# A change to a kernel

A Trainium2 kernel in raw Bass. Each change is traced through the code before it is run; then its result is given, and at the end why.

## The inputs

From the reference program:

~~~python
kernel_name = 'mk_early_fusion_d1_tok_img1024_r4_8daf4b'
~~~

The reference program's inputs, by name, type and shape:

~~~text
x: float32 [32, 3, 96, 96]
txt: float32 [32, 32, 256]
L0_tok_ln1_g: float32 [768]
L0_tok_ln1_b: float32 [768]
L0_tok_W_proj: float32 [768, 256]
L0_tok_b_proj: float32 [256]
L0_tok_ln2_g: float32 [256]
L0_tok_ln2_b: float32 [256]
L0_tok_cls_token: float32 [1, 1, 256]
L0_tok_pos_emb: float32 [1, 37, 256]
L0_attn_q_w: float32 [16, 64, 256]
L0_attn_q_b: float32 [16, 1, 64]
L0_attn_k_w: float32 [16, 64, 256]
L0_attn_k_b: float32 [16, 1, 64]
L0_attn_v_w: float32 [16, 64, 256]
L0_attn_v_b: float32 [16, 1, 64]
L0_attn_l_w: float32 [256, 1024]
L0_attn_l_b: float32 [1, 256]
L0_ffn_w_g: float32 [256, 8]
L0_ffn_c_fc: float32 [8, 256, 1024]
L0_ffn_c_proj: float32 [8, 1024, 256]
~~~

## The kernel

This version passes the check below. Parts that the changes do not touch are left out, as marked.

~~~python
from contextlib import ExitStack
import concourse.bass as bass
from concourse import mybir
F32 = mybir.dt.float32
F32R = mybir.dt.float32r
BF16 = mybir.dt.bfloat16
I32 = mybir.dt.int32
U32 = mybir.dt.uint32
ALU = mybir.AluOpType
ACT = mybir.ActivationFunctionType
AX = mybir.AxisListType.X
BATCH, SEQ, D = 32, 69, 256
NPATCH, NTXT, PD = 36, 32, 768
HEADS, HD = 16, 64
NEXP, FF, TOPK = 8, 1024, 2
TOKENS = BATCH * SEQ
CAP = TOPK * 5 * TOKENS // (4 * NEXP)
CAP += CAP % 2
EPS = 1e-5
SCALE = HD ** -0.5
KD = D // 128
KP = PD // 128
KF = FF // 128
PAIRS = HEADS // 2
PT = BATCH * NPATCH // 128
PIECE = 3 * HEADS * HD // 6
A_LN = 3
PBUF = 5
WARM = 8
BPG = 4
GROUPS = BATCH // BPG
GT = BPG * SEQ
TPG = 3
TR = GT // TPG
TILES = GROUPS * TPG
NQKV = 3 * PAIRS
START = [*range(8), *range(16, 20), *range(8, 16), *range(20, NQKV)]
UNITS = 2 * BPG
UH = HEADS // 2
UP = UH // 2
ROW = D + 1 + NEXP
XT = 6
XR = -(-CAP // (2 * XT)) * 2
SIZES = [min(XR, CAP - t * XR) for t in range(XT)]
HALVES = ((0, XT // 2 * XR), (XT // 2 * XR, CAP))
CHOICES = TOPK * NEXP
PARTS = 2
SPOTS = NEXP * PARTS * XT
PICKS = 11
PLACED = 4
SPREAD = 4
FOUND = 4
FAR = 1 << 15
# ... lines 54 to 73 left out
POS_RUNS = runs(0, 1 + NPATCH)
PATCH_RUNS = [patch_runs(p) for p in range(PT)]
def moved(p, last):
    return 16 * sum(len(PATCH_RUNS[i]) for i in range(p, last + 1, 4))
TEXT_RUNS = runs(1 + NPATCH, NTXT)
class Step:
    def __init__(self, i, k=None, span=1):
        self.i, self.k, self.span = i, k, span
    def of(self, f):
        if self.k is None:
            return f(self.i)
        return self.k * (f(self.i + self.span) - f(self.i)) + f(self.i)
def sweep(eng, body, n, head, tail, span):
    for i in range(head):
        body(Step(i))
    with eng.Fori(0, (n - head - tail) // span) as k:
        for i in range(head, head + span):
            body(Step(i, k, span))
    for i in range(n - tail, n):
        body(Step(i))
def wait(eng, sem, step, f):
    assert step.k is None or f(step.i) >= 0
    if step.k is not None or f(step.i) > 0:
        eng.wait_ge(sem, step.of(f))
def wait_apart(eng, sem, step, f):
    wait(eng, sem, step, f)
    if step.k is not None:
        eng.nop(nofuse=True)
def bank_uses():
    order = [("xt", 0, c) for c in range(KD)] + [("qkv", 0, c) for c in START]
    for g in range(GROUPS + 1):
        for u in range(UNITS):
            order += group_uses(g, u)
    order += [("table", GROUPS - 1, 0)]
    return {use: (n % 2, n // 2 + 1) for n, use in enumerate(order)}
def qkv_of(u):
    first = (0, 0, 5, 8, 12, 15, 19, 22, NQKV)
    return range(first[u], first[u + 1])
def group_uses(g, u):
    uses = []
    if g >= 1:
        uses += {0: [("proj", g - 1, c) for c in range(KD)],
                 2: [("ytr", g - 1, 0), ("ytr", g - 1, 1)],
                 4: [("x2t", g - 1, c) for c in range(KD)],
                 5: [("logit", g - 1, 0)],
                 7: [("rank", g - 1, 0)]}.get(u, [])
    if g >= 2 and u == 1:
        uses += [("table", g - 2, 0)]
    if g + 1 < GROUPS:
        if u == 0:
            uses += [("xt", g + 1, c) for c in range(KD)]
        uses += [("qkv", g + 1, c) for c in qkv_of(u)]
    return uses
def program(nc, patches, txt, ln1_g, ln1_b, w_proj, b_proj, ln2_g, ln2_b, cls, pos,
            w_qkv, b_qkv, w_l, b_l, w_g, c_fc, c_proj, ident_in, id_parts, out):
    USE = bank_uses()
    x2_dram = nc.dram_tensor("token_rows", (TOKENS, ROW), F32, kind="Internal").ap()
    ctx = ExitStack()
    with ctx:
        def sb(name, shape, dt=F32, stack=ctx):
            return stack.enter_context(nc.sbuf_tensor(name, shape, dt))
        def sem(name):
            return ctx.enter_context(nc.semaphore(name))
        pair = [ctx.enter_context(nc.psum_tensor(f"pair{i}", [128, 2, 512], F32)) for i in range(2)]
        shared = [ctx.enter_context(nc.psum_tensor(f"shared{i}", [128, 512], F32)) for i in range(2)]
        vt_ps = ctx.enter_context(nc.psum_tensor("vt_ps", [128, 512], F32))
        ct_ps = ctx.enter_context(nc.psum_tensor("ct_ps", [128, 512], F32))
        ident = sb("ident", [128, 128])
        held = sb("held", [128, TILES * D])
        rows = held[0:TR, :].rearrange("p (t d) -> p t d", d=D)
        xg = [held[0:XR, i * XT * ROW:(i + 1) * XT * ROW].rearrange("p (t n) -> p t n", n=ROW) for i in range(2)]
# ... lines 145 to 191 left out
        qkv = [sb(f"qkv{i}", [128, NQKV, GT], F32, bmem) for i in range(2)]
# ... lines 193 to 265 left out
            sem(n) for n in ("s_zeros", "s_half", "s_masks", "s_n_rs", "s_m_rs"))
        s_a_ln, s_a_std, s_z_rs, s_turned, s_stat, s_pT, s_pT_hi, s_pT_lo, s_z, s_z1, s_z_ln, s_zmul, s_zrow = (
            sem(n) for n in ("s_a_ln", "s_a_std", "s_z_rs", "s_turned", "s_stat", "s_pT", "s_pT_hi", "s_pT_lo", "s_z", "s_z1", "s_z_ln",
                             "s_zmul", "s_zrow"))
        s_wp_hi, s_wp_lo, s_wq_hi, s_wq_lo, s_wq_lo2, s_wl_hi, s_wl_lo, s_gb, s_cs, s_sums = (
            sem(n) for n in ("s_wp_hi", "s_wp_lo", "s_wq_hi", "s_wq_lo", "s_wq_lo2", "s_wl_hi", "s_wl_lo", "s_gb", "s_cs", "s_sums"))
        s_full = [sem(f"s_full{i}") for i in range(2)]
        s_free = [sem(f"s_free{i}") for i in range(2)]
        s_h, s_n_ln, s_xn, s_xT_hi, s_xT_lo = (sem(n) for n in ("s_h", "s_n_ln", "s_xn", "s_xT_hi", "s_xT_lo"))
        s_vt, s_score, s_top, s_sub, s_exp, s_zs, s_zi, s_val, s_ctx, s_c_hi, s_c_lo = (
            sem(n) for n in ("s_vt", "s_score", "s_top", "s_sub", "s_exp", "s_zs", "s_zi", "s_val", "s_ctx", "s_c_hi", "s_c_lo"))
        s_h2, s_h2_out, s_m_ln, s_x2 = (sem(n) for n in ("s_h2", "s_h2_out", "s_m_ln", "s_x2"))
        s_pick, s_place, s_found, s_found_ix, s_chosen, s_rank, s_gap, s_egap, s_prob, s_ids, s_sent = (
            sem(n) for n in ("s_pick", "s_place", "s_found", "s_found_ix", "s_chosen", "s_rank", "s_gap", "s_egap",
# ... lines 280 to 287 left out
        y_banks = [shared[0], shared[1], pair[0][:, 0, :], pair[0][:, 1, :], shared[0], shared[1]]
        def use(kind, step, shift, c):
            bank = USE[(kind, step.i + shift, c)][0]
            return bank, lambda i: USE[(kind, i + shift, c)][1]
        def f32(ap):
            return ap.bitcast(F32)
# ... lines 294 to 296 left out
        def _(sp):
# ... lines 298 to 347 left out
                move_rows(i)
            out_tile = out.rearrange("(t p) d -> p t d", p=TR)
            def stage_b(st):
                g = st.of(lambda i: i)
                wait_apart(sp, s_h2, st, lambda i: i + 1)
                sp.dma_start(out_tile[:, bass.ds(g * TPG, TPG), :], h2[:, :, :]).then_inc(s_h2_out, 16)
            sweep(sp, stage_b, GROUPS, 1, 3, 2)
            def load_fc(e):
                sp.dma_start(raw_fc[:, :, :], c_fc[e].rearrange("o (k p) n -> p (o k) n", p=128)).then_inc(s_fcl, 16)
            def load_pj(e):
                sp.dma_start(raw_pj[:, :, :], c_proj[e].rearrange("o (k p) n -> p (o k) n", p=128)).then_inc(s_pjl, 16)
            bank, n = USE[("logit", GROUPS - 1, 0)]
            sp.wait_ge(s_full[bank], n)
            sp.wait_ge(s_c_lo, UNITS * GROUPS)
            sp.wait_ge(s_free[0], USE[("logit", GROUPS - 1, 0)][1] - 1)
            load_fc(slice(0, 1))
            load_pj(slice(0, 1))
# ... lines 365 to 375 left out
        def _(pool):
# ... lines 377 to 406 left out
            def add_positions(st, shift):
                g = st.of(lambda i: i + shift)
                r = rows[:, g * TPG:(g + 1) * TPG, 0:D] if st.k is None else rows[:, bass.ds(g * TPG, TPG), 0:D]
                pool.tensor_tensor(r, r, pos_sb[:, :, :], ALU.add).then_inc(s_h, 1)
# ... lines 411 to 424 left out
            def rows_here(last):
                for p in range(4):
                    pool.wait_ge(s_rows[p], moved(p, last))
            def root_in(st, shift):
                root(n_rs[:, :], st, s_n_ln, lambda i: 3 * (i + shift + 1), s_n_rs)
# ... lines 430 to 453 left out
            def root_mid(st, shift):
                if st.i + shift >= 1:
                    wait_apart(pool, s_sent, st, lambda i: 16 * (i + shift))
                root(m_rs[:, :], st, s_m_ln, lambda i: 3 * (i + shift + 1), s_m_rs)
                g = st.of(lambda i: i + shift)
                t = slice(g * TPG, (g + 1) * TPG) if st.k is None else bass.ds(g * TPG, TPG)
                pool.tensor_copy(sent[:, :, D:D + 1].bitcast(I32), ids[:, t, :]).then_inc(s_ids, 1)
            def weigh(st, shift):
                def before(n):
                    wait(pool, s_prob, st, lambda i: 6 * (i + shift) + n)
                wait(pool, s_pick, st, lambda i: PICKS * (i + shift + 1))
                pool.tensor_tensor(gap[:, :], best[:, 1, :], best[:, 0, :], ALU.subtract).then_inc(s_gap, 1)
                wait(pool, s_egap, st, lambda i: i + shift + 1)
                pool.tensor_tensor(denom[:, :], e_gap[:, :], minus1[0:TR, :], ALU.subtract).then_inc(s_prob, 1)
                before(1)
                pool.tensor_tensor(prob[:, 0, :], denom[:, :], minus1[0:TR, :], ALU.pow).then_inc(s_prob, 1)
                before(2)
                pool.tensor_tensor(prob[:, 1, :], prob[:, 0, :], e_gap[:, :], ALU.mult).then_inc(s_prob, 1)
                before(3)
                for k in range(TOPK):
                    pool.tensor_tensor(part[:, k, :, :], chosen[:, :, k, :],
                                       prob[:, k, :].unsqueeze(2).broadcast_to([TR, TPG, NEXP]), ALU.mult).then_inc(s_prob, 1)
                before(5)
                pool.tensor_tensor(sent[:, :, D + 1:], part[:, 0, :, :], part[:, 1, :, :], ALU.add).then_inc(s_prob, 1)
            def store_x2(st, shift):
                wait(pool, s_prob, st, lambda i: 6 * (i + shift + 1))
                wait(pool, s_ids, st, lambda i: i + shift + 1)
                wait_apart(pool, s_x2, st, lambda i: i + shift + 1)
                g = st.of(lambda i: i + shift)
                pool.dma_start(x2_tile[:, bass.ds(g * TPG, TPG), :], sent[:, :, :]).then_inc(s_sent, 16)
            def spread(st, shift):
                def before(n):
                    wait(pool, s_spread, st, lambda i: SPREAD * (i + shift) + n)
# ... lines 487 to 498 left out
                if st.i + shift >= 1:
                    bank, nth = use("table", st, shift - 1, 0)
                    wait(pool, s_free[bank], st, nth)
                pool.tensor_tensor(in_spot[:, :, :, :],
                                   chosen[:, :, :, :].rearrange("p t k e -> p (t k) e").unsqueeze(3)
                                   .broadcast_to([TR, TPG * TOPK, NEXP, PARTS * XT]),
                                   tile_id[:, :, :, :].rearrange("p c n s -> p c (n s)").unsqueeze(2)
                                   .broadcast_to([TR, TPG * TOPK, NEXP, PARTS * XT]), ALU.mult).then_inc(s_spread, 1)
            def stage_b(st):
                if st.i + 1 < GROUPS:
                    root_in(st, 1)
                if st.i + 2 < GROUPS:
                    add_positions(st, 2)
                if st.i >= 1:
                    root_mid(st, -1)
                    weigh(st, -1)
                    store_x2(st, -1)
                    spread(st, -1)
                if st.i == 0:
                    pool.wait_ge(s_masks, 13)
                    pool.wait_ge(s_parts, 16)
                if st.i == GROUPS - 1:
                    pool.wait_ge(s_h2, GROUPS - 3)
                    for i in range(2):
                        pool.memset(xg[i][:, :, :], 0.0).then_inc(s_zeros, 1)
            rows_here(2)
            add_positions(Step(0), 1)
            rows_here(PT - 1)
            sweep(pool, stage_b, GROUPS, 2, 2, 2)
            root_mid(Step(GROUPS), -1)
            weigh(Step(GROUPS), -1)
            store_x2(Step(GROUPS), -1)
            spread(Step(GROUPS), -1)
            def fetch(st, shift):
                p = (st.i + shift) % 2
# ... lines 534 to 557 left out
        def _(act):
# ... lines 559 to 597 left out
            def put_qkv(st, shift, c):
                bank, nth = use("qkv", st, shift, c)
                wait(act, s_full[bank], st, nth)
                act.activation(qkv[(st.i + shift) % 2][:, c, :], shared[bank][:, 0:GT], ACT.Identity,
                               bias=bq_sb[:, c:c + 1]).then_inc(s_free[bank], 1)
            def put_xT(st, shift):
                for c in range(KD):
                    bank, nth = use("xt", st, shift, c)
                    wait(act, s_full[bank], st, nth)
                    act.activation(xT_hi[:, c, :], shared[bank][:, 0:GT], ACT.Copy).then_inc(s_xT_hi, 1)
            def put_exp(st, u):
                n = lambda i: UNITS * i + u + 1
                wait(act, s_sub, st, lambda i: n(i) + 1)
                e = expo[(u + 1) % 2][:, :, :]
                act.activation(e, e, ACT.Exp, scale=SCALE).then_inc(s_exp, 1)
            def put_ctx(st, u):
                wait(act, s_ctx, st, lambda i: UNITS * i + u + 1)
                act.activation(ctx_hi[:, UP * (u % 2):UP * (u % 2 + 1), SEQ * (u // 2):SEQ * (u // 2 + 1)],
                               ct_ps[:, 0:UP * SEQ].rearrange("p (k n) -> p k n", k=UP), ACT.Copy)\
                    .then_inc(s_c_hi, 1)
            def put_y(st, shift):
                for c in range(KD):
                    bank, nth = use("proj", st, shift, c)
                    wait(act, s_full[bank], st, nth)
                    act.activation(yT[:, c, :], shared[bank][:, 0:GT], ACT.Identity,
                                   bias=bl_sb[:, c:c + 1]).then_inc(s_free[bank], 1)
            def put_gap(st, shift):
                wait(act, s_gap, st, lambda i: i + shift + 1)
                act.activation(e_gap[:, :], gap[:, :], ACT.Exp).then_inc(s_egap, 1)
            def put_x2T(st, shift):
                for c in range(KD):
                    bank, nth = use("x2t", st, shift, c)
                    wait(act, s_full[bank], st, nth)
                    act.activation(x2T[:, c, :], shared[bank][:, 0:GT], ACT.Copy).then_inc(s_free[bank], 1)
            act.wait_ge(s_const, 48)
            put_xT(Step(0), 0)
# ... lines 634 to 636 left out
                if n == 11:
                    put_exp(Step(-1), UNITS - 1)
            def stage_b(st):
                more, before = st.i + 1 < GROUPS, st.i >= 1
                for u in range(UNITS):
                    blocks = list(qkv_of(u)) if more else []
                    if u == 4 and before:
                        put_x2T(st, -1)
                    ahead = 3 if u == 1 else 2
                    for c in blocks[:-1][:ahead]:
                        put_qkv(st, 1, c)
                    if u == 0 and before:
                        put_y(st, -1)
                    if u == 0 and more:
                        put_xT(st, 1)
                    if u == UNITS - 1:
                        put_ctx(st, u)
                    if more or u + 1 < UNITS:
                        put_exp(st, u)
                    for c in blocks[:-1][ahead:]:
                        put_qkv(st, 1, c)
                    if u < UNITS - 1:
                        put_ctx(st, u)
                    for c in blocks[-1:]:
                        put_qkv(st, 1, c)
                    if u == 7 and before:
                        put_gap(st, -1)
            sweep(act, stage_b, GROUPS, 2, 2, 2)
            put_y(Step(GROUPS), -1)
            put_x2T(Step(GROUPS), -1)
            put_gap(Step(GROUPS), -1)
            def split_fc(st, shift, q):
                wait(act, s_fcl, st, lambda i: 16 * (i + shift + 1))
                wait(act, s_mid, st, lambda i: KF * (i + shift))
                w = slice(q * FF // 4, (q + 1) * FF // 4)
# ... lines 672 to 702 left out
        def _(dve):
# ... lines 704 to 742 left out
            def norm_in(st, shift):
                src = rows_of(st, shift)
                wait(dve, s_h, st, lambda i: i + shift + 1)
                for t in range(TPG):
                    stats = dve.bn_stats(n_stat[:, t, :], src[t])
                stats.then_inc(s_n_ln, 1)
                wait_apart(dve, s_n_ln, st, lambda i: 3 * (i + shift) + 1)
                for t in range(TPG):
                    stats = dve.bn_aggr(n_mv[:, t, :], n_stat[:, t, :])
                stats.then_inc(s_n_ln, 1)
                wait(dve, s_n_ln, st, lambda i: 3 * (i + shift) + 2)
                dve.tensor_scalar(n_rs[:, :], n_mv[:, :, 1], EPS, None, ALU.add).then_inc(s_n_ln, 1)
            def low_wl(h):
                dve.wait_ge(s_wl_hi, h + 1)
                w = slice(h * PAIRS // 2, (h + 1) * PAIRS // 2)
                dve.tensor_tensor(wl_lo[:, w, :], wl_raw[:, w, :], f32(wl_hi[:, w, :]), ALU.subtract).then_inc(s_wl_lo, 1)
            def norm_in_end(st, shift):
                src = rows_of(st, shift)
                wait(dve, s_n_rs, st, lambda i: i + shift + 1)
                for t in range(TPG):
                    done = dve.tensor_scalar(xn[:, t, :], src[t], n_mv[:, t, 0:1], n_rs[:, t:t + 1],
                                             ALU.subtract, ALU.mult)
                done.then_inc(s_xn, 1)
# ... lines 766 to 792 left out
            low_wl(0)
            def low_xT(st, shift):
                for c in range(KD):
                    bank, nth = use("xt", st, shift, c)
                    wait(dve, s_xT_hi, st, lambda i: KD * (i + shift) + c + 1)
                    dve.tensor_tensor(xT_lo[:, c, :], shared[bank][:, 0:GT], f32(xT_hi[:, c, :]), ALU.subtract)\
                        .then_inc(s_xT_lo, 1)
                    dve.wait_ge(s_xT_lo, st.of(lambda i: KD * (i + shift) + c + 1))
                    dve.sem_inc(s_free[bank], 1)
            def take_max(st, u):
                sc = pair[u % 2][0:SEQ, :, 0:UP * SEQ].rearrange("s e (q k) -> s e q k", k=SEQ)
                tp = top[:, :].rearrange("s (e q) -> s e q", e=2)
                ex = expo[u % 2][:, :, :].rearrange("s (e q) k -> s e q k", e=2)
                wait(dve, s_score, st, lambda i: UNITS * i + u + 1)
                dve.tensor_reduce(tp, sc, AX, ALU.max).then_inc(s_top, 1)
                wait(dve, s_top, st, lambda i: UNITS * i + u + 1)
                wait(dve, s_ctx, st, lambda i: UNITS * i + u - 1)
                dve.tensor_tensor(ex, sc, tp.unsqueeze(3).broadcast_to([SEQ, 2, UP, SEQ]), ALU.subtract)\
                    .then_inc(s_sub, 1)
            def weigh_values(st, u):
                wait(dve, s_exp, st, lambda i: UNITS * i + u + 1)
                dve.tensor_reduce(zsum[:, :], expo[u % 2][:, :, :], AX, ALU.add).then_inc(s_zs, 1)
                wait(dve, s_zs, st, lambda i: UNITS * i + u + 1)
                dve.reciprocal(zinv[:, :], zsum[:, :]).then_inc(s_zi, 1)
                wait(dve, s_zi, st, lambda i: UNITS * i + u + 1)
                wait(dve, s_vt, st, lambda i: UNITS * i + u + 1)
                wait(dve, s_ctx, st, lambda i: UNITS * i + u - 1)
                zi = zinv[:, :].rearrange("s (e q) -> s q e", e=2).unsqueeze(3).broadcast_to([SEQ, UP, 2, HD])
                dve.tensor_tensor(vals[u % 2][:, :, :].rearrange("s (q e) d -> s q e d", e=2),
                                  vt_ps[0:SEQ, :].rearrange("s (q e d) -> s q e d", e=2, d=HD), zi, ALU.mult)\
                    .then_inc(s_val, 1)
            def low_ctx(st, u):
                at = (slice(None), slice(UP * (u % 2), UP * (u % 2 + 1)), slice(SEQ * (u // 2), SEQ * (u // 2 + 1)))
                wait(dve, s_c_hi, st, lambda i: UNITS * i + u + 1)
                dve.tensor_tensor(ctx_lo[at], ct_ps[:, 0:UP * SEQ].rearrange("p (k n) -> p k n", k=UP),
                                  f32(ctx_hi[at]), ALU.subtract).then_inc(s_c_lo, 1)
            def residual(st, shift):
                g = st.of(lambda i: i + shift)
                parts = ((0, 1), (1, TPG))
                for n, (a, b) in enumerate(parts):
                    bank, nth = use("ytr", st, shift, n)
                    wait(dve, s_full[bank], st, nth)
                    src = rows[:, g * TPG + a:g * TPG + b, 0:D] if st.k is None else rows[:, bass.ds(g * TPG + a, b - a), 0:D]
                    dve.tensor_tensor(h2[:, a:b, :], shared[bank][0:TR, 0:(b - a) * D].rearrange("p (t d) -> p t d", d=D),
                                      src, ALU.add).then_inc(s_free[bank], 1)
            def norm_mid(st, shift):
                for n in range(2):
                    bank, nth = use("ytr", st, shift, n)
                    wait(dve, s_free[bank], st, nth)
                dve.sem_inc(s_h2, 1)
                for t in range(TPG):
                    stats = dve.bn_stats(m_stat[:, t, :], h2[:, t, :])
                stats.then_inc(s_m_ln, 1)
                wait_apart(dve, s_m_ln, st, lambda i: 3 * (i + shift) + 1)
                for t in range(TPG):
                    stats = dve.bn_aggr(m_mv[:, t, :], m_stat[:, t, :])
                stats.then_inc(s_m_ln, 1)
                wait(dve, s_m_ln, st, lambda i: 3 * (i + shift) + 2)
                dve.tensor_scalar(m_rs[:, :], m_mv[:, :, 1], EPS, None, ALU.add).then_inc(s_m_ln, 1)
# ... lines 852 to 857 left out
            def put_logits(st, shift):
                bank, nth = use("logit", st, shift, 0)
                wait(dve, s_h2_out, st, lambda i: 16 * (i + shift + 1))
                wait(dve, s_full[bank], st, nth)
                dve.tensor_copy(logits[:, :, :], shared[bank][0:TR, 0:TPG * NEXP].rearrange("p (t e) -> p t e", e=NEXP))\
                    .then_inc(s_free[bank], 1)
            def pick(st, shift, k):
                at = 6 * k
                src = (logits, rest)[k][:, :, :]
                def before(n):
                    wait(dve, s_pick, st, lambda i: PICKS * (i + shift) + n)
# ... lines 869 to 890 left out
                else:
                    dve.tensor_tensor(chosen_b[:, :, :], chosen[:, :, :, :].rearrange("p t k e -> p t (k e)"),
                                      sign[:, :, :].rearrange("p k e -> p (k e)").unsqueeze(1)
                                      .broadcast_to([TR, TPG, CHOICES]), ALU.mult).then_inc(s_chosen, 1)
            def put_place(st, shift):
                bank, nth = use("rank", st, shift, 0)
                every_choice = [TR, TPG * TOPK, XT + 1]
                def before(n):
                    wait(dve, s_place, st, lambda i: PLACED * (i + shift) + n)
                wait(dve, s_full[bank], st, nth)
                dve.tensor_tensor(rank[:, :, :], shared[bank][0:TR, 0:TPG * CHOICES].rearrange("p (t c) -> p t c", c=CHOICES),
                                  carry[0:TR, :].unsqueeze(1).broadcast_to([TR, TPG, CHOICES]), ALU.add).then_inc(s_rank, 1)
                wait(dve, s_rank, st, lambda i: i + shift + 1)
                dve.tensor_tensor(carry[:, :], carry[:, :], shared[bank][0:XR, TPG * CHOICES:(TPG + 1) * CHOICES], ALU.add)\
                    .then_inc(s_free[bank], 1)
                dve.tensor_tensor(rank[:, :, :], rank[:, :, :], chosen[:, :, :, :].rearrange("p t k e -> p t (k e)"), ALU.mult)\
                    .then_inc(s_place, 1)
                before(1)
                dve.tensor_reduce(place[:, :], rank[:, :, :].rearrange("p t (k e) -> p (t k) e", e=NEXP), AX, ALU.add)\
                    .then_inc(s_place, 1)
                before(2)
                wait(dve, s_spread, st, lambda i: SPREAD * (i + shift))
                dve.tensor_tensor(reached[:, :, :], place[:, :].unsqueeze(2).broadcast_to(every_choice),
                                  begins[:, :].unsqueeze(1).broadcast_to(every_choice), ALU.is_ge).then_inc(s_reach, 1)
                wait(dve, s_reach, st, lambda i: i + shift + 1)
                dve.tensor_reduce(tile_no[:, :], reached[:, :, 0:XT], AX, ALU.add).then_inc(s_place, 1)
                before(3)
                dve.scalar_tensor_tensor(row_no[:, :], tile_no[:, :], -float(XR), place[:, :], ALU.mult, ALU.add)\
                    .then_inc(s_place, 1)
                before(4)
                dve.tensor_tensor(in_row[:, :, :], row_no[:, :].unsqueeze(2).broadcast_to([TR, TPG * TOPK, XR]),
                                  spot[:, :].unsqueeze(1).broadcast_to([TR, TPG * TOPK, XR]), ALU.is_equal).then_inc(s_in_row, 1)
                wait(dve, s_free[bank], st, nth)
            def add_table(st, shift):
                bank, nth = use("table", st, shift, 0)
                wait(dve, s_full[bank], st, nth)
                flat = table[:, :, :, :].rearrange("p c n s -> p (c n s)")
                dve.tensor_tensor(flat, flat, shared[bank][0:XR, 0:TOPK * SPOTS], ALU.add).then_inc(s_free[bank], 1)
            low_xT(Step(0), 0)
            low_wl(1)
            take_max(Step(0), 0)
            def stage_b(st):
                more, before = st.i + 1 < GROUPS, st.i >= 1
                for u in range(UNITS):
                    if u == 0 and st.i == 0:
                        dve.wait_ge(s_masks, 13)
                    if u == 0 and more:
                        norm_in(st, 1)
                    if u == 2 and before:
                        residual(st, -1)
                    weigh_values(st, u)
                    if u == 0 and more:
                        norm_in_end(st, 1)
                    if u == 5 and before:
                        put_logits(st, -1)
                    if u == 1 and st.i >= 2:
                        add_table(st, -2)
                    if u == 7 and before:
                        put_place(st, -1)
                    if u == UNITS - 1:
                        low_ctx(st, u)
                    if u + 1 < UNITS:
                        take_max(st, u + 1)
                    elif more:
                        take_max(Step(st.i + 1, st.k, st.span), 0)
                    if u == 2 and before:
                        norm_mid(st, -1)
                    if u == 3 and before:
                        norm_mid_end(st, -1)
                    if u == 5 and before:
                        pick(st, -1, 0)
                    if u == 6 and before:
                        pick(st, -1, 1)
                    if u == 0 and more:
                        low_xT(st, 1)
                    if u < UNITS - 1:
                        low_ctx(st, u)
            sweep(dve, stage_b, GROUPS, 2, 2, 2)
            last = Step(GROUPS)
            add_table(last, -2)
            residual(last, -1)
            norm_mid(last, -1)
            norm_mid_end(last, -1)
            put_logits(last, -1)
            pick(last, -1, 0)
            pick(last, -1, 1)
# ... lines 977 to 981 left out
            bank, nth = USE[("table", GROUPS - 1, 0)]
            dve.wait_ge(s_free[bank], nth)
            dve.scalar_tensor_tensor(token[:, :, :], table[:, :, 0, :], 128.0, table[:, :, 1, :], ALU.mult, ALU.add)\
                .then_inc(s_found, 1)
# ... lines 986 to 1020 left out
                def put_y(t):
                    wait(dve, s_y, st, lambda i: XT * i + t + 1)
                    n = SIZES[t]
                    w = xg[p][0:n, t, col:col + 1] if st.k is None else xg[p][0:n, t, bass.ds(col, 1)]
                    dve.tensor_scalar(yrow[p][0:n, t, :], y_banks[t][0:n, 0:D], w, None, ALU.mult).then_inc(s_yrow, 1)
# ... lines 1026 to 1053 left out
        def _(pe):
# ... lines 1055 to 1076 left out
            def project(i):
# ... lines 1078 to 1092 left out
                pe.wait_ge(s_stat, i + 1)
                pe.matmul(shared[p][:, 0:D], stat_row[p][:, :], sums[:, :], start=False, stop=True).then_inc(s_z, 1)
            pe.wait_ge(s_ident, 16)
            turn_patches(0)
# ... lines 1097 to 1105 left out
                    warm(WARM)
            def free(st, kind, shift, c):
                bank, nth = use(kind, st, shift, c)
                wait(pe, s_free[bank], st, lambda i: nth(i) - 1)
                return bank
            def taken(st, kind, shift, blocks):
                for bank in range(2):
                    mine = [c for c in blocks if USE[(kind, st.i + shift, c)][0] == bank]
                    if mine:
                        wait(pe, s_free[bank], st, lambda i: USE[(kind, i + shift, mine[-1])][1])
            def ready(st, kind, nxt, shift):
                if use(kind, st, shift, KD - 1)[0] != use(nxt, st, shift, 0)[0]:
                    taken(st, kind, shift, [KD - 1])
            def turn_x(st, shift, blocks=range(KD)):
                wait(pe, s_xn, st, lambda i: i + shift + 1)
                for c in blocks:
                    bank = free(st, "xt", shift, c)
                    for t in range(TPG):
                        done = pe.transpose(shared[bank][:, t * TR:(t + 1) * TR], xn[:, t, c * 128:(c + 1) * 128],
                                            ident[0:TR, 0:TR])
                    done.then_inc(s_full[bank], 1)
            def project_qkv(st, shift, c):
                if c == 0:
                    wait(pe, s_xT_lo, st, lambda i: KD * (i + shift + 1))
                bank = free(st, "qkv", shift, c)
                w = slice(c * 128, (c + 1) * 128)
                three(shared[bank][:, 0:GT], [(wq_hi[:, k, w], wq_lo[:, k, w], xT_hi[:, k, :], xT_lo[:, k, :])
                                              for k in range(KD)]).then_inc(s_full[bank], 1)
            def turn_values(st, u):
                b, h = u // 2, u % 2
                blocks = range(2 * PAIRS + UP * h, 2 * PAIRS + UP * (h + 1))
                taken(st, "qkv", 0, blocks)
                wait(pe, s_val, st, lambda i: UNITS * i + u)
                for q, c in enumerate(blocks):
                    done = pe.transpose(vt_ps[0:SEQ, q * 128:(q + 1) * 128],
                                        qkv[st.i % 2][:, c, b * SEQ:(b + 1) * SEQ], ident[:, :])
                done.then_inc(s_vt, 1)
            def score(st, u):
                b, h = u // 2, u % 2
                s = slice(b * SEQ, (b + 1) * SEQ)
                taken(st, "qkv", 0, range(2 * UP * h, 2 * UP * (h + 1)))
                wait(pe, s_sub, st, lambda i: UNITS * i + u - 1)
                for q in range(UP):
                    for e in range(2):
                        c, r = 2 * (UP * h + q), slice(HD * e, HD * (e + 1))
                        done = pe.matmul(pair[u % 2][0:SEQ, e, q * SEQ:(q + 1) * SEQ], qkv[st.i % 2][r, c + 1, s],
                                         qkv[st.i % 2][r, c, s], start=True, stop=True)
                done.then_inc(s_score, 1)
            def context(st, u):
                wait(pe, s_exp, st, lambda i: UNITS * i + u + 1)
                wait(pe, s_val, st, lambda i: UNITS * i + u + 1)
                wait(pe, s_c_lo, st, lambda i: UNITS * i + u)
                for q in range(UP):
                    for e in range(2):
                        done = pe.matmul(ct_ps[HD * e:HD * (e + 1), q * SEQ:(q + 1) * SEQ], vals[u % 2][:, 2 * q + e, :],
                                         expo[u % 2][:, UP * e + q, :], start=True, stop=True)
                done.then_inc(s_ctx, 1)
            def project_out(st, shift):
                wait(pe, s_c_lo, st, lambda i: UNITS * (i + shift + 1))
                for c in range(KD):
                    bank = free(st, "proj", shift, c)
                    w = slice(c * 128, (c + 1) * 128)
                    three(shared[bank][:, 0:GT], [(wl_hi[:, k, w], wl_lo[:, k, w], ctx_hi[:, k, :], ctx_lo[:, k, :])
                                                  for k in range(PAIRS)]).then_inc(s_full[bank], 1)
            def turn_y(st, shift):
                ready(st, "proj", "ytr", shift)
                for n, tiles in enumerate((range(1), range(1, TPG))):
                    bank = free(st, "ytr", shift, n)
                    for t in tiles:
                        for c in range(KD):
                            at = (t - tiles[0]) * D + c * 128
                            done = pe.transpose(shared[bank][0:TR, at:at + 128], yT[:, c, t * TR:(t + 1) * TR], ident[:, :])
                    done.then_inc(s_full[bank], 1)
            def turn_x2(st, shift):
                wait(pe, s_x2, st, lambda i: i + shift + 1)
                for c in range(KD):
                    bank = free(st, "x2t", shift, c)
                    for t in range(TPG):
                        done = pe.transpose(shared[bank][:, t * TR:(t + 1) * TR], sent[:, t, c * 128:(c + 1) * 128],
                                            ident[0:TR, 0:TR])
                    done.then_inc(s_full[bank], 1)
            def logit(st, shift):
                ready(st, "x2t", "logit", shift)
                bank = free(st, "logit", shift, 0)
                for t in range(TPG):
                    for c in range(KD):
                        done = pe.matmul(shared[bank][0:TR, t * NEXP:(t + 1) * NEXP], x2T[:, c, t * TR:(t + 1) * TR],
                                         wg_sb[:, c, :], start=(c == 0), stop=(c == KD - 1))
                done.then_inc(s_full[bank], 1)
            def count(st, shift):
                wait(pe, s_chosen, st, lambda i: i + shift + 1)
                bank = free(st, "rank", shift, 0)
                for t in range(TPG):
                    for b in range(t + 1):
                        pe.matmul(shared[bank][0:TR, t * CHOICES:(t + 1) * CHOICES], (tri[:, :] if b == t else ones[:, 0:TR]),
                                  chosen_b[:, b, :], start=(b == 0), stop=(b == t))
                for b in range(TPG):
                    done = pe.matmul(shared[bank][0:XR, TPG * CHOICES:(TPG + 1) * CHOICES], ones[:, :],
                                     chosen_b[:, b, :], start=(b == 0), stop=(b == TPG - 1))
                done.then_inc(s_full[bank], 1)
            def tabulate(st, shift):
                wait(pe, s_in_row, st, lambda i: i + shift + 1)
                wait(pe, s_spread, st, lambda i: SPREAD * (i + shift + 1))
                bank = free(st, "table", shift, 0)
                for k in range(TOPK):
                    for t in range(TPG):
                        c = t * TOPK + k
                        done = pe.matmul(shared[bank][0:XR, k * SPOTS:(k + 1) * SPOTS], in_row[:, c, :],
                                         in_spot[:, c, :, :].rearrange("p e s -> p (e s)"), start=(t == 0), stop=(t == TPG - 1))
                done.then_inc(s_full[bank], 1)
            pe.wait_ge(s_z1, PT)
            turn_x(Step(0), 0)
# ... lines 1218 to 1223 left out
            pe.wait_ge(s_const, 48)
            pe.wait_ge(s_wl_lo, 2)
            pe.wait_ge(s_masks, 5)
            def stage_b(st):
                more, before = st.i + 1 < GROUPS, st.i >= 1
                for u in range(UNITS):
                    if u == 2 and before:
                        turn_y(st, -1)
                    turn_values(st, u)
                    if u + 1 < UNITS:
                        score(st, u + 1)
                    elif more:
                        score(Step(st.i + 1, st.k, st.span), 0)
                    if u == 0 and before:
                        project_out(st, -1)
                    if u == 1 and st.i >= 2:
                        tabulate(st, -2)
                    if u == 0 and more:
                        turn_x(st, 1, range(1))
                    if u == 4 and before:
                        turn_x2(st, -1)
                    if u == 5 and before:
                        logit(st, -1)
                    if u == 7 and before:
                        count(st, -1)
                    blocks = list(qkv_of(u)) if more else []
                    for c in blocks[:-1]:
                        project_qkv(st, 1, c)
                    context(st, u)
                    if u == 0 and more:
                        turn_x(st, 1, range(1, KD))
                    for c in blocks[-1:]:
                        project_qkv(st, 1, c)
            sweep(pe, stage_b, GROUPS, 2, 2, 2)
            last = Step(GROUPS)
            project_out(last, -1)
            tabulate(last, -2)
            turn_y(last, -1)
            turn_x2(last, -1)
            logit(last, -1)
            count(last, -1)
            tabulate(last, -1)
# ... lines 1266 to 1276 left out
            for c in range(KD):
                turn_slots(Step(0), 0, c)
            def multiply(st, t, blocks):
                r = slice(t * XR, t * XR + SIZES[t])
                return three(y_banks[t][0:SIZES[t], 0:D],
# ... lines 1282 to 1311 left out
def kernel(x, txt, L0_tok_ln1_g, L0_tok_ln1_b, L0_tok_W_proj, L0_tok_b_proj, L0_tok_ln2_g, L0_tok_ln2_b,
# ... lines 1313 to 1317 left out
    def blocks(w):
        return np.asarray(w).reshape(PAIRS, 128, -1)
    TOKEN_NO = np.arange(TOKENS).reshape(TILES, TR).T
# ... lines 1321 to 1338 left out
    for name, a in inputs.items():
        arrays[name] = np.ascontiguousarray(a)
        args[name] = nc.dram_tensor(name, arrays[name].shape, mybir.dt.from_np(arrays[name].dtype), kind="ExternalInput").ap()
    out = nc.dram_tensor("out", (TOKENS, D), F32, kind="ExternalOutput").ap()
# ... lines 1343 to 1346 left out
~~~

## The check

Each version is built for the chip and then run in the instruction-level simulator with its race detector on. The run must end, and the outputs must be finite and agree with the reference within bounds. A version can fail by a data race, a semaphore race, a deadlock, NaN or inf, wrong values, a read of memory that it has not written, or a refusal by the build. The simulator fills memory that was never written with NaN and refuses most reads of bytes that still belong to an earlier tile.

## Change 1, to the kernel above

~~~diff
--- before.py
+++ after.py
@@ -36,6 +36,7 @@
 NQKV = 3 * PAIRS
 START = [*range(8), *range(16, 20), *range(8, 16), *range(20, NQKV)]
 UNITS = 2 * BPG
+BANKS = 4
 UH = HEADS // 2
 UP = UH // 2
 ROW = D + 1 + NEXP
@@ -105,12 +106,14 @@
         for u in range(UNITS):
             order += group_uses(g, u)
     order += [("table", GROUPS - 1, 0)]
-    return {use: (n % 2, n // 2 + 1) for n, use in enumerate(order)}
+    return {use: (n % BANKS, n // BANKS + 1) for n, use in enumerate(order)}
 def qkv_of(u):
     first = (0, 0, 5, 8, 12, 15, 19, 22, NQKV)
     return range(first[u], first[u + 1])
 def group_uses(g, u):
     uses = []
+    if u == 0 and g + 1 < GROUPS:
+        uses += [("xt", g + 1, c) for c in range(KD)]
     if g >= 1:
         uses += {0: [("proj", g - 1, c) for c in range(KD)],
                  2: [("ytr", g - 1, 0), ("ytr", g - 1, 1)],
@@ -120,8 +123,6 @@
     if g >= 2 and u == 1:
         uses += [("table", g - 2, 0)]
     if g + 1 < GROUPS:
-        if u == 0:
-            uses += [("xt", g + 1, c) for c in range(KD)]
         uses += [("qkv", g + 1, c) for c in qkv_of(u)]
     return uses
 def program(nc, patches, txt, ln1_g, ln1_b, w_proj, b_proj, ln2_g, ln2_b, cls, pos,
@@ -135,7 +136,7 @@
         def sem(name):
             return ctx.enter_context(nc.semaphore(name))
         pair = [ctx.enter_context(nc.psum_tensor(f"pair{i}", [128, 2, 512], F32)) for i in range(2)]
-        shared = [ctx.enter_context(nc.psum_tensor(f"shared{i}", [128, 512], F32)) for i in range(2)]
+        shared = [ctx.enter_context(nc.psum_tensor(f"shared{i}", [128, 512], F32)) for i in range(2)] + [pair[1][:, i, :] for i in range(2)]
         vt_ps = ctx.enter_context(nc.psum_tensor("vt_ps", [128, 512], F32))
         ct_ps = ctx.enter_context(nc.psum_tensor("ct_ps", [128, 512], F32))
         ident = sb("ident", [128, 128])
@@ -269,8 +270,8 @@
                              "s_zmul", "s_zrow"))
         s_wp_hi, s_wp_lo, s_wq_hi, s_wq_lo, s_wq_lo2, s_wl_hi, s_wl_lo, s_gb, s_cs, s_sums = (
             sem(n) for n in ("s_wp_hi", "s_wp_lo", "s_wq_hi", "s_wq_lo", "s_wq_lo2", "s_wl_hi", "s_wl_lo", "s_gb", "s_cs", "s_sums"))
-        s_full = [sem(f"s_full{i}") for i in range(2)]
-        s_free = [sem(f"s_free{i}") for i in range(2)]
+        s_full = [sem(f"s_full{i}") for i in range(BANKS)]
+        s_free = [sem(f"s_free{i}") for i in range(BANKS)]
         s_h, s_n_ln, s_xn, s_xT_hi, s_xT_lo = (sem(n) for n in ("s_h", "s_n_ln", "s_xn", "s_xT_hi", "s_xT_lo"))
         s_vt, s_score, s_top, s_sub, s_exp, s_zs, s_zi, s_val, s_ctx, s_c_hi, s_c_lo = (
             sem(n) for n in ("s_vt", "s_score", "s_top", "s_sub", "s_exp", "s_zs", "s_zi", "s_val", "s_ctx", "s_c_hi", "s_c_lo"))
@@ -505,10 +506,9 @@
                                    tile_id[:, :, :, :].rearrange("p c n s -> p c (n s)").unsqueeze(2)
                                    .broadcast_to([TR, TPG * TOPK, NEXP, PARTS * XT]), ALU.mult).then_inc(s_spread, 1)
             def stage_b(st):
-                if st.i + 1 < GROUPS:
-                    root_in(st, 1)
                 if st.i + 2 < GROUPS:
                     add_positions(st, 2)
+                    root_in(st, 2)
                 if st.i >= 1:
                     root_mid(st, -1)
                     weigh(st, -1)
@@ -523,6 +523,7 @@
                         pool.memset(xg[i][:, :, :], 0.0).then_inc(s_zeros, 1)
             rows_here(2)
             add_positions(Step(0), 1)
+            root_in(Step(0), 1)
             rows_here(PT - 1)
             sweep(pool, stage_b, GROUPS, 2, 2, 2)
             root_mid(Step(GROUPS), -1)
@@ -640,28 +641,27 @@
                 more, before = st.i + 1 < GROUPS, st.i >= 1
                 for u in range(UNITS):
                     blocks = list(qkv_of(u)) if more else []
+                    if u == 0 and more:
+                        put_xT(st, 1)
                     if u == 4 and before:
                         put_x2T(st, -1)
-                    ahead = 3 if u == 1 else 2
-                    for c in blocks[:-1][:ahead]:
+                    if u >= 1:
+                        put_ctx(st, u - 1)
+                    elif before:
+                        put_ctx(Step(st.i - 1, st.k, st.span), UNITS - 1)
+                    if u == 0 and before:
+                        put_exp(st, u)
+                        put_y(st, -1)
+                    for c in blocks[:1]:
                         put_qkv(st, 1, c)
-                    if u == 0 and before:
-                        put_y(st, -1)
-                    if u == 0 and more:
-                        put_xT(st, 1)
-                    if u == UNITS - 1:
-                        put_ctx(st, u)
-                    if more or u + 1 < UNITS:
+                    if (more or u + 1 < UNITS) and not (u == 0 and before):
                         put_exp(st, u)
-                    for c in blocks[:-1][ahead:]:
-                        put_qkv(st, 1, c)
-                    if u < UNITS - 1:
-                        put_ctx(st, u)
-                    for c in blocks[-1:]:
+                    for c in blocks[1:]:
                         put_qkv(st, 1, c)
                     if u == 7 and before:
                         put_gap(st, -1)
             sweep(act, stage_b, GROUPS, 2, 2, 2)
+            put_ctx(Step(GROUPS - 1), UNITS - 1)
             put_y(Step(GROUPS), -1)
             put_x2T(Step(GROUPS), -1)
             put_gap(Step(GROUPS), -1)
@@ -800,7 +800,7 @@
                     dve.wait_ge(s_xT_lo, st.of(lambda i: KD * (i + shift) + c + 1))
                     dve.sem_inc(s_free[bank], 1)
             def take_max(st, u):
-                sc = pair[u % 2][0:SEQ, :, 0:UP * SEQ].rearrange("s e (q k) -> s e q k", k=SEQ)
+                sc = pair[0][0:SEQ, :, 0:UP * SEQ].rearrange("s e (q k) -> s e q k", k=SEQ)
                 tp = top[:, :].rearrange("s (e q) -> s e q", e=2)
                 ex = expo[u % 2][:, :, :].rearrange("s (e q) k -> s e q k", e=2)
                 wait(dve, s_score, st, lambda i: UNITS * i + u + 1)
@@ -809,11 +809,12 @@
                 wait(dve, s_ctx, st, lambda i: UNITS * i + u - 1)
                 dve.tensor_tensor(ex, sc, tp.unsqueeze(3).broadcast_to([SEQ, 2, UP, SEQ]), ALU.subtract)\
                     .then_inc(s_sub, 1)
-            def weigh_values(st, u):
+            def add_up(st, u):
                 wait(dve, s_exp, st, lambda i: UNITS * i + u + 1)
                 dve.tensor_reduce(zsum[:, :], expo[u % 2][:, :, :], AX, ALU.add).then_inc(s_zs, 1)
                 wait(dve, s_zs, st, lambda i: UNITS * i + u + 1)
                 dve.reciprocal(zinv[:, :], zsum[:, :]).then_inc(s_zi, 1)
+            def weigh_values(st, u):
                 wait(dve, s_zi, st, lambda i: UNITS * i + u + 1)
                 wait(dve, s_vt, st, lambda i: UNITS * i + u + 1)
                 wait(dve, s_ctx, st, lambda i: UNITS * i + u - 1)
@@ -928,27 +929,30 @@
                 dve.tensor_tensor(flat, flat, shared[bank][0:XR, 0:TOPK * SPOTS], ALU.add).then_inc(s_free[bank], 1)
             low_xT(Step(0), 0)
             low_wl(1)
+            norm_in(Step(0), 1)
+            norm_in_end(Step(0), 1)
             take_max(Step(0), 0)
             def stage_b(st):
                 more, before = st.i + 1 < GROUPS, st.i >= 1
                 for u in range(UNITS):
                     if u == 0 and st.i == 0:
                         dve.wait_ge(s_masks, 13)
+                    add_up(st, u)
                     if u == 0 and more:
-                        norm_in(st, 1)
+                        low_xT(st, 1)
                     if u == 2 and before:
                         residual(st, -1)
-                    weigh_values(st, u)
-                    if u == 0 and more:
-                        norm_in_end(st, 1)
                     if u == 5 and before:
                         put_logits(st, -1)
+                    if u >= 1:
+                        low_ctx(st, u - 1)
+                    elif before:
+                        low_ctx(Step(st.i - 1, st.k, st.span), UNITS - 1)
+                    weigh_values(st, u)
                     if u == 1 and st.i >= 2:
                         add_table(st, -2)
                     if u == 7 and before:
                         put_place(st, -1)
-                    if u == UNITS - 1:
-                        low_ctx(st, u)
                     if u + 1 < UNITS:
                         take_max(st, u + 1)
                     elif more:
@@ -961,12 +965,13 @@
                         pick(st, -1, 0)
                     if u == 6 and before:
                         pick(st, -1, 1)
-                    if u == 0 and more:
-                        low_xT(st, 1)
-                    if u < UNITS - 1:
-                        low_ctx(st, u)
+                    if u == 1 and st.i + 2 < GROUPS:
+                        norm_in(st, 2)
+                    if u == 4 and st.i + 2 < GROUPS:
+                        norm_in_end(st, 2)
             sweep(dve, stage_b, GROUPS, 2, 2, 2)
             last = Step(GROUPS)
+            low_ctx(Step(GROUPS - 1), UNITS - 1)
             add_table(last, -2)
             residual(last, -1)
             norm_mid(last, -1)
@@ -1109,7 +1114,7 @@
                 wait(pe, s_free[bank], st, lambda i: nth(i) - 1)
                 return bank
             def taken(st, kind, shift, blocks):
-                for bank in range(2):
+                for bank in range(BANKS):
                     mine = [c for c in blocks if USE[(kind, st.i + shift, c)][0] == bank]
                     if mine:
                         wait(pe, s_free[bank], st, lambda i: USE[(kind, i + shift, mine[-1])][1])
@@ -1144,11 +1149,11 @@
                 b, h = u // 2, u % 2
                 s = slice(b * SEQ, (b + 1) * SEQ)
                 taken(st, "qkv", 0, range(2 * UP * h, 2 * UP * (h + 1)))
-                wait(pe, s_sub, st, lambda i: UNITS * i + u - 1)
+                wait(pe, s_sub, st, lambda i: UNITS * i + u)
                 for q in range(UP):
                     for e in range(2):
                         c, r = 2 * (UP * h + q), slice(HD * e, HD * (e + 1))
-                        done = pe.matmul(pair[u % 2][0:SEQ, e, q * SEQ:(q + 1) * SEQ], qkv[st.i % 2][r, c + 1, s],
+                        done = pe.matmul(pair[0][0:SEQ, e, q * SEQ:(q + 1) * SEQ], qkv[st.i % 2][r, c + 1, s],
                                          qkv[st.i % 2][r, c, s], start=True, stop=True)
                 done.then_inc(s_score, 1)
             def context(st, u):
@@ -1227,35 +1232,34 @@
             def stage_b(st):
                 more, before = st.i + 1 < GROUPS, st.i >= 1
                 for u in range(UNITS):
+                    if u == 0 and more:
+                        turn_x(st, 1)
                     if u == 2 and before:
                         turn_y(st, -1)
-                    turn_values(st, u)
-                    if u + 1 < UNITS:
-                        score(st, u + 1)
-                    elif more:
-                        score(Step(st.i + 1, st.k, st.span), 0)
-                    if u == 0 and before:
-                        project_out(st, -1)
-                    if u == 1 and st.i >= 2:
-                        tabulate(st, -2)
-                    if u == 0 and more:
-                        turn_x(st, 1, range(1))
                     if u == 4 and before:
                         turn_x2(st, -1)
                     if u == 5 and before:
                         logit(st, -1)
                     if u == 7 and before:
                         count(st, -1)
-                    blocks = list(qkv_of(u)) if more else []
-                    for c in blocks[:-1]:
-                        project_qkv(st, 1, c)
-                    context(st, u)
-                    if u == 0 and more:
-                        turn_x(st, 1, range(1, KD))
-                    for c in blocks[-1:]:
+                    if u >= 1:
+                        context(st, u - 1)
+                    elif before:
+                        context(Step(st.i - 1, st.k, st.span), UNITS - 1)
+                    turn_values(st, u)
+                    if u + 1 < UNITS:
+                        score(st, u + 1)
+                    elif more:
+                        score(Step(st.i + 1, st.k, st.span), 0)
+                    if u == 1 and st.i >= 2:
+                        tabulate(st, -2)
+                    if u == 0 and before:
+                        project_out(st, -1)
+                    for c in qkv_of(u) if more else ():
                         project_qkv(st, 1, c)
             sweep(pe, stage_b, GROUPS, 2, 2, 2)
             last = Step(GROUPS)
+            context(Step(GROUPS - 1), UNITS - 1)
             project_out(last, -1)
             tabulate(last, -2)
             turn_y(last, -1)
~~~

### Trace

1. Hunks in order.
 - `BANKS = 4`; `bank_uses` deals uses by `n % BANKS`, count `n // BANKS + 1`.
 - `group_uses` puts the two `xt` uses at the front of a group.
 - `shared` gains `pair[1][:, 0, :]` and `pair[1][:, 1, :]`; `s_full`, `s_free` become four each.
 - Pool: `root_in` moves to shift 2, with one prologue call.
 - ACT: order inside `stage_b`; `put_ctx` is one unit late.
 - DVE: `take_max` reads `pair[0]` only; `add_up` is split off; `norm_in`, `norm_in_end`, `low_xT`, `low_ctx` move.
 - PE: `taken` covers four banks; `score` writes `pair[0]` and waits for one more `s_sub`; `turn_x` comes first and `context` is one unit late.

2. Single score buffer. `score(u+1)` waits `s_sub >= 8i+u+1`, the count after `take_max(u)` has done its subtraction, its last read of `pair[0]`. `put_exp(u)` waits `8i+u+2`, the subtraction for unit u+1, which is the unit it exponentiates. `take_max(u+1)` needs `s_ctx >= 8i+u`, so `context(u-1)` has finished with `expo[(u+1)%2]`. That use closes on `wait(pe, s_sub, st, lambda i: UNITS * i + u)`.

3. Late context. PE in unit u: `context(u-1)` needs `s_exp` and `s_val` of 8i+u and `s_c_lo` of 8i+u-1. DVE gives `weigh_values(u-1)` in the previous unit, and `low_ctx(u-2)` before that. `turn_values(u)` then needs `s_val >= 8i+u`, already given. ACT's `put_ctx(u-1)` and DVE's `low_ctx(u-1)` follow with no reversed dependence. At a group boundary `project_out` comes after `context(prev, 7)`, and `put_ctx(st, 0)` waits for the next context, issued behind `project_out` on PE, where matmuls complete in program order. So `ctx_hi` is safe.

4. Earlier normalisation. The prologue calls for group 1 need `s_h >= 2`, `s_n_rs >= 2`; Pool now does `add_positions(Step(0), 1)` then `root_in(Step(0), 1)`. `norm_in_end(Step(0), 1)` overwrites `xn` after `low_xT(Step(0), 0)`, which waited for `s_xT_hi`, itself behind PE's `s_full`: group 0's transposes are over. In the sweep, `norm_in_end(st, 2)` at u=4 follows `low_xT(st, 1)`, which proves the same for group i+1. The bodies of `rows_of` and `root` are left out and are not judged.

5. Number of uses. GROUPS = 8. A steady group has 2 xt + 2 proj + 2 ytr + 2 x2t + 1 logit + 1 rank + 1 table + 24 qkv = 35. The opening has n = 0..25; group 0 is 26..51; group 1, without a table, is 52..85; group 2 is 86..120; group 3 is 121..155; group 4 is 156..190; group 5 is 191..225; group 6 begins at 226.

6. Does a loop body return to the same bank? `sweep(..., GROUPS, 2, 2, 2)` runs steps 0, 1, then `Fori` over steps 2, 3 with k = 0, 1, then steps 6, 7. `use` takes `bank = USE[(kind, step.i + shift, c)][0]`, a Python number fixed for both trips; only the count follows k. Two groups are 70 uses: 70 % 2 = 0, so two banks repeated exactly. 70 % 4 = 2, so with four they do not. Trip k=1 physically uses the banks of n-70, two away from the table.

7. Does trip k=1 fail by itself? Its first use, `("xt", 5, 0)`, is n = 156: table bank 0, count 40. The emitted bank is that of n = 86, bank 2. PE waits `s_free[2] >= 39`; bank 2 has had n = 2, 6, ..., 154, which is 39 uses. Every bank has had exactly 39 by n = 155, since 156 = 4*39. Thereafter each block of four advances all four banks once, with counts 40, 41 and so on. The trip's own fill and free waits remain consistent.

8. `taken` in trip k=1 for values filled at step 3: `turn_values(4, 1)` looks for c23 (n=155, bank 3, count 39) at bank 1, count 39, the rank use. That does not prove the copy of c23. Yet `xt 5 c1` in `turn_x` waits `s_free[3] >= 39`, which is n=155's release, earlier on PE. This one is covered.

9. Totals after trip k=1. It makes 70 uses: offsets 0,1 mod 4 go to banks 2 and 3, 18 each; offsets 2,3 go to banks 0 and 1, 17 each. Bank totals: 0 and 1 have 56, 2 and 3 have 57. The table assumes by n=225 the reverse: 57, 57, 56, 56. The tail steps use table banks again.

10. First tail use. Step 6 on PE begins with `turn_x(st, 1)`: `("xt", 7, 0)` is n=226, bank 2, count 57, so it waits `s_free[2] >= 56`. The last physical use of bank 2 was n=224, `("qkv", 6, 22)`, whose release is number 57; 56 is n=220's. `("xt", 7, 1)`, n=227, waits `s_free[3] >= 56`, while n=225, c23, holds release 57. PE order is c22, c23, then these transposes. `s_xn >= 8` was given by DVE at u=4 of step 5. No wait orders the transposes after ACT's reads `shared[bank][:, 0:GT]` for c22 and c23. ACT even has `put_exp(st, 7)` between c22 and c23, so c23's copy is late. PE writes `pair[1][:, 1, :]` over columns ACT has yet to read or is reading.

11. The reader has the same fault. ACT's `put_xT` for group 7 waits `s_full[2] >= 57`, a value c22's own fill already gave, so it need not see the transposes at all. The Trainium skill's PSUM page also makes a TensorE write with a ScalarE read in one bank and quadrant a collision error.

12. Further on: `project_out(st, -1)` in step 6 is n=228, bank 0, count 58, waiting `s_free[0] >= 57`. Bank 0 has 56 uses, and its next is this one. PE would stop there for ever. This comes after the writes of step 10 in PE's order, with `context`, `turn_values` and `score` between.

13. Weighing. Space is unchanged in PSUM and the operands are legal. The loop period of 70 uses does not fit four banks. The unordered PE writes to banks 2 and 3 at the start of step 6 are met first, and exist on every schedule; the hang at `project_out` follows. The forecast is a data race, with deadlock as the alternative if the race is not reported before PE stops.

Verdict before the run: it fails with a data race (chance of passing: 3 in 100).

### Result

The version failed with a data race.

~~~text
PsumBankConflict: PSUM bank conflict (core 0): Activation READ(pair1) and the earlier PE WRITE(pair1) both use PSUM bank 2, partitions 0-31, and nothing orders them: the earlier instruction is PE instruction #2708 and engine Activation is only synchronized with PE instructions through #2699.
Prior Instruction I-7028 :  PE Matmult out=[dt.float32@pair1_set+184:[[1024, 128], [1, 92]]] in=[dt.float32@ident_set:[[128, 92], [1, 92]], dt.float32@xn_set+512:[[768, 92], [1, 128]]] start_tensor_calc=True stop_tensor_calc=True is_transpose=True tile_size=(128, 128) tile_position=(0, 0)  update:S[s_full2]++1
Current Instruction I-1584 : ACT Activation wait:S[s_full2]>=R[Activation_tmp_1581] out=[dt.float32@qkv0_set+6072:[[6624, 128], [1, 276]]] in=[dt.float32@pair1_set:[[1024, 128], [1, 276]], dt.float32@bq_sb_set+22:[[24, 128], [1, 1]], 1, 0] func=ActivationFunctionType.Identity  update:S[s_free2]++1
~~~

## Trying a fix

Steps 6, 9 and 10 found this fault. PE instruction #2708 is the transpose of xn into pair1, bank 2, that fills `("xt", 7, 0)`; the ACT reader into qkv0 with bq_sb+22 is c22 of group 6. The repair tried here makes the two-group period a multiple of `BANKS` and counts each bank separately. SP's `s_free[0]` wait, which mixes the `logit` count with bank 0, is mended too.

~~~diff
--- before.py
+++ after.py
@@ -104,8 +104,15 @@
     order = [("xt", 0, c) for c in range(KD)] + [("qkv", 0, c) for c in START]
     for g in range(GROUPS + 1):
+        if 2 <= g < GROUPS - 1:
+            order += [None]
         for u in range(UNITS):
             order += group_uses(g, u)
     order += [("table", GROUPS - 1, 0)]
-    return {use: (n % BANKS, n // BANKS + 1) for n, use in enumerate(order)}
+    uses, counts = {}, [0] * BANKS
+    for n, use in enumerate(order):
+        if use is not None:
+            counts[n % BANKS] += 1
+            uses[use] = (n % BANKS, counts[n % BANKS])
+    return uses
 def qkv_of(u):
     first = (0, 0, 5, 8, 12, 15, 19, 22, NQKV)
@@ -361,5 +368,5 @@
             sp.wait_ge(s_full[bank], n)
             sp.wait_ge(s_c_lo, UNITS * GROUPS)
-            sp.wait_ge(s_free[0], USE[("logit", GROUPS - 1, 0)][1] - 1)
+            sp.wait_ge(s_free[USE[("ytr", GROUPS - 1, 1)][0]], USE[("ytr", GROUPS - 1, 1)][1])
             load_fc(slice(0, 1))
             load_pj(slice(0, 1))
~~~

One empty slot before each of groups 2 to 6 makes a steady group 36 slots, so both loop trips use the same banks, including values filled in group 1. Counts skip the empty slots and stay exact. All five empty slots fall on bank 2, so its count ends five lower; left-out lines that assume equal counts would break. The expert phase after the loops has not been reached yet. A pass is likely. Chance of passing: 77 in 100.

The patched version passed the check.

The pass confirms that a 36-slot steady group lets both trips use their table banks. This is a cure at its source; the patched version was not run on a chip. It gives up one bank turn in each of groups 2 to 6, where some reuses come after three uses instead of four. The SP hunk was not tested alone and is not proven needed. `sweep` still does not check that a period fits `BANKS`.

## Why change 1 failed

The rule is that a bank's writer must be ordered after that bank's last reader. The count in `free` proves this across the end of the loop only if the bank fixed by `use` in a loop body is the table's bank on the last trip too; inside trip k=1 the shifted banks and their counts still agreed. Before the change two banks divided the 70 uses of a trip exactly.

The Trainium skill's PSUM page says that a TensorE write and a ScalarE read at once in one bank and quadrant raise an error and give wrong data. Even without overlap, a late read gets the transposed data, so a chip is exposed to harm (not run).

The trace in hindsight. The forecast of a data race was right. Steps 6, 9 and 10 decided it and hold on a recount: the bank is fixed for both trips, the totals differ from the table after the loop, and the first tail transposes wait for a release that came too early.

The result settles the order of the faults: the conflict is reported first, and the hang of step 12 was not reached. The patched version lacks its cause, since its loop returns to the same banks and its counts are kept for each bank. Step 4 left `rows_of` and `root` unjudged, and the verdict did not need them.

To carry over. When a rotation's length changes and a rolled loop fixes the slot while only the count follows the trip, check that the slots that one trip advances, empty ones included, are a multiple of the new length (the patched trip still makes 70 uses, over 72 slots), and compare per-slot totals with the table at the first step after the loop.
